# A change to a kernel

A Trainium2 kernel in raw Bass. Each change is traced through the code before it is run; then its result is given, and at the end why.

## The inputs

The reference program's inputs, by name, type and shape:

~~~text
r_bottom_mlp_out: float32 [2048, 128]
ids: int32 [2048, 27]
tbl_0: float32 [1000, 128]
tbl_1: float32 [12500, 128]
tbl_2: float32 [1000, 128]
tbl_3: float32 [1000, 128]
tbl_4: float32 [125000, 128]
tbl_5: float32 [1000, 128]
tbl_6: float32 [1250, 128]
tbl_7: float32 [1250, 128]
tbl_8: float32 [1000, 128]
tbl_9: float32 [1250, 128]
tbl_10: float32 [1000, 128]
tbl_11: float32 [12500, 128]
tbl_12: float32 [1000, 128]
tbl_13: float32 [12500, 128]
tbl_14: float32 [1000, 128]
tbl_15: float32 [1250, 128]
tbl_16: float32 [1250, 128]
tbl_17: float32 [1000, 128]
tbl_18: float32 [1000, 128]
tbl_19: float32 [12500, 128]
tbl_20: float32 [1250, 128]
tbl_21: float32 [1250, 128]
tbl_22: float32 [1250, 128]
tbl_23: float32 [12500, 128]
tbl_24: float32 [1000, 128]
tbl_25: float32 [1250, 128]
tbl_26: float32 [1000, 128]
W_top1: float32 [607, 512]
b_top1: float32 [512]
W_top2: float32 [512, 256]
b_top2: float32 [256]
W_top3: float32 [256, 1]
~~~

## The kernel

This version passes the check below. Parts that the changes do not touch are left out, as marked.

~~~python
import concourse.bass as bass
from concourse import mybir
from contextlib import ExitStack
BATCH, FEATURES, D = 2048, 27, 128
SMALL_VOCAB = 1000
ONEHOT_TABLES = 11
HALF, TILE = 256, 128
HALVES = BATCH // HALF
FIRST, LAST = 0, HALVES - 1
PAD = 32
GROUP = 4
# ... lines 12 to 20 stand in the diff
    return isinstance(i, int) and i == h
def slots(vocabs):
# ... lines 23 to 44 stand in the diff
    ACT = mybir.ActivationFunctionType
    gathered, onehot = slots([t.shape[0] for t in tables])
    NG, NO = len(gathered), len(onehot)
    VB = 8
    VP = SMALL_VOCAB // VB
    VP_A = VP // 16 * 16
    FQ = 4
    TQ = (NG + FQ - 1) // FQ
    RAWS = 5
    units = [tuple(range(q, min(q + 2, NO))) for q in range(0, NO, 2)]
# ... lines 55 to 57 left out
    HOT_SLOTS = 4
# ... lines 59 to 62 left out
    BUILD_BANKS, GRAM_BANKS = 2, 4
# ... lines 64 to 67 left out
    def nth(*use):
        return plan.index(use)
# ... lines 70 to 74 left out
        return a == parts_of(parts[a][0])[-1]
    def inside_before(a):
        return len([b for b in range(a) if not ends_unit(b)])
    EARLY = 2
    JT = TILE // GROUP
    DUO = GROUP // 2
    STRIP = DUO * PAD
    GB = JT // 4
    GRAMS = 4
# ... lines 84 to 99 stand in the diff
        return use_1(i, M1 + M2)
    ctx = ExitStack()
    with ctx:
        def sb(name, shape, dt):
            return ctx.enter_context(nc.sbuf_tensor(name, shape, dt))
        def sem(name):
            return ctx.enter_context(nc.semaphore(name))
        KIB = 1024
        arena_at = (nc.sbuf_base + 31) // 32 * 32
        arena = sb("arena", [128, 20 * KIB // 4], fp32)
        weight_arena_at = (nc.sbuf_base + 31) // 32 * 32
        weight_arena = sb("weight_arena", [128, 14 * KIB // 4], fp32)
        def in_arena(name, shape, dt, at):
            return nc.alloc_sbuf_tensor_at(name, shape, dt, offset=arena_at + at)
        def in_weight_arena(name, shape, dt, at):
# ... lines 115 to 129 stand in the diff
        idx = sb("idx", [128, BATCH // TILE, FEATURES], i32)
        table = sb("table", [128, NO, 2, VB * D], fp32r)
        id_raw = sb("id_raw", [128, ID_SLOTS, 2, HALF], i32)
        hot = sb("hot", [128, HOT_SLOTS, VS, 2, HALF], fp32r)
        vocab_i = sb("vocab_i", [128, VB], i32)
        vocab = sb("vocab", [128, VB], fp32)
        ident = sb("ident", [128, 128], fp32)
        bot = sb("bot", [128, HALF], fp32)
        botT = sb("botT", [128, 2, HALF], fp32r)
        w1p = sb("w1p", [CHUNK, 2, 3, H1], fp32r)
        w1b = sb("w1b", [128, 2, H1], fp32r)
        w2s = sb("w2s", [128, M1, H2], fp32)
        w3s = sb("w3s", [128, M2], fp32)
        b1s = sb("b1s", [128, M1], fp32)
        b2s = sb("b2s", [128, M2], fp32)
        ps_build = [ctx.enter_context(nc.psum_tensor(f"ps_build{i}", [128, 512], fp32)) for i in range(BUILD_BANKS)]
        ps_gram = [ctx.enter_context(nc.psum_tensor(f"ps_gram{i}", [128, 1024], fp32)) for i in range(2)]
        ps_dense = [ctx.enter_context(nc.psum_tensor(f"ps_dense{i}", [128, 512], fp32)) for i in range(2)]
        consts_made = sem("consts_made")
        weights_in = sem("weights_in")
        idx_in = [sem(f"idx_in{s}") for s in range(2)]
        rows_in = [[sem(f"rows_in{t}_{u}") for u in range(TQ)] for t in range(2)]
        raw_in = [sem(f"raw_in{s}") for s in range(RAWS)]
# ... lines 153 to 159 stand in the diff
        weights_high = sem("weights_high")
        weights_low = sem("weights_low")
        loads_begun = sem("loads_begun")
        gathers_begun = sem("gathers_begun")
        hot_made = sem("hot_made")
        hot_used = sem("hot_used")
        built = sem("built")
        emb_done = sem("emb_done")
        grammed = [sem(f"grammed{b}") for b in range(2)]
        gram_dve = sem("gram_dve")
        gram_act = sem("gram_act")
        densed = sem("densed")
        bot_high = sem("bot_high")
        bot_low = sem("bot_low")
        pair_high = sem("pair_high")
# ... lines 175 to 180 stand in the diff
        id_shifted = sem("id_shifted")
        out_done = sem("out_done")
        WEIGHT_LOADS = 7
        TILE_OUT = 16 * GROUP
        def gram_piece(t, b):
            src = gram_banks[b][0:GM, 0:GB * DUO * PG].rearrange("p (g c) -> p c g", g=GB)
# ... lines 187 to 206 stand in the diff
            def load_idx(s, t0, t1):
                src = ids.rearrange("(t p) f -> p t f", p=TILE)
                sp.dma_start(idx[:, t0:t1, :], src[:, t0:t1, :]).then_inc(idx_in[s], 16)
            def load_ids(at, n):
                unit = units[n]
                src = ids_onehot[unit[0]:unit[-1] + 1, bass.ds(at, HALF)]
                s = n % ID_SLOTS
                sp.dma_start(id_raw[:, s, 0:len(unit), :],
                             src.unsqueeze(0).broadcast_to([128, len(unit), HALF])).then_inc(id_in[s], 16)
            def load_bottom(at):
                sp.dma_start(bot[:, :], bottom[:, bass.ds(at, HALF)]).then_inc(bot_in, 16)
            def load_table(q):
                src = tables[onehot[q]].rearrange("(p v) d -> p (v d)", v=VB)
                sp.dma_start(raw[0:VP_A, q % RAWS, :], src[0:VP_A, :]).then_inc(raw_in[q % RAWS], 16)
                sp.dma_start(raw[VP_A:VP, q % RAWS, :], src[VP_A:VP, :]).then_inc(raw_in[q % RAWS], 16)
            def store(i, at):
                sp.wait_ge(dense_act, (M2 + 1) * (i + 1))
                sp.sem_inc(loads_begun, 1)
                sp.dma_start(out[bass.ds(at, HALF), :].rearrange("b o -> o b"), y[:, :]).then_inc(out_done, 16)
            def next_ids(i, m, at, n):
                sp.wait_ge(hot_made, HOTS * i + parts_of(m)[-1] + 1)
                sp.sem_inc(loads_begun, 1)
                load_ids(at, n)
            def next_bottom(i, at):
                sp.wait_ge(bot_low, i)
                sp.sem_inc(loads_begun, 1)
                load_bottom(at)
            def write_gram(i, t):
                sp.wait_ge(gram_dve, GRAMS * i + 2 * (t + 1))
                sp.wait_ge(gram_act, GRAMS * i + 2 * (t + 1))
                sp.sem_inc(loads_begun, 1)
                for k in range(GROUP):
# ... lines 239 to 260 stand in the diff
                if more:
                    next_ids(i, 4, at + HALF, 1)
                    next_ids(i, 5, at + HALF, 2)
                    write_gram(i, 0)
                store(i - 1, at - HALF)
            load_idx(0, 0, 1)
            load_ids(0, 0)
            load_table(0)
            load_ids(0, 1)
# ... lines 270 to 273 left out
            load_idx(1, 1, BATCH // TILE)
            load_table(4)
            for q in range(RAWS, NO):
                sp.wait_ge(table_low, q - RAWS + 1)
                sp.sem_inc(loads_begun, 1)
# ... lines 279 to 286 left out
            next_ids(0, 3, HALF, 0)
            next_ids(0, 4, HALF, 1)
            next_ids(0, 5, HALF, 2)
            write_gram(0, 0)
            half(1, HALF)
            with sp.Fori(2, LAST) as i:
                half(i, sp.snap(i * HALF))
            half(LAST, LAST * HALF, False)
            store(LAST, LAST * HALF)
            sp.wait_ge(out_done, 16 * HALVES)
        @block.gpsimd
        def _(pool):
            nc.gpsimd.iota(vocab_i[:, :], pattern=[[1, VB]], base=0, channel_multiplier=VB).then_inc(consts_made, 1)
            nc.gpsimd.memset(ident[:, :], 0.0).then_inc(consts_made, 1)
            pool.wait_ge(consts_made, 2)
            nc.gpsimd.affine_select(out=ident[:, :], in_=ident[:, :], compare_op=ALU.not_equal, fill=1.0, base=0,
                                    pattern=[[-1, 128]], channel_multiplier=1).then_inc(consts_made, 1)
            def gather(i, t):
                for u in range(TQ):
                    if i > 0:
                        pool.wait_ge(built, BUILDS * (i - 1) + nth("tile", t, u) + 1)
                    pool.sem_inc(gathers_begun, 1)
                    for s in bank_slots(u):
                        f = gathered[s]
                        nc.gpsimd.indirect_dma_start(
                            rows[:, t, s * D:(s + 1) * D], None, tables[f],
# ... lines 313 to 317 left out
            for i in range(1, HALVES):
# ... lines 319 to 321 left out
        def _(dve):
            def low_part(dst, whole, high):
                return nc.vector.tensor_tensor(dst, whole, high.bitcast(fp32), ALU.subtract)
            def split_table(q):
                dve.wait_ge(table_high, q + 1)
                low_part(table[0:VP, q, LOW, :], raw[0:VP, q % RAWS, :], table[0:VP, q, HIGH, :]).then_inc(table_low, 1)
            def make_hot(i, a):
                n, v0 = parts[a]
                w = len(units[n])
                shifted = id_raw[0:VP, n % ID_SLOTS, 0:w, :].bitcast(fp32)
                if v0 == 0:
                    s = n % ID_SLOTS
                    per_half = len(range(s, len(units), ID_SLOTS))
                    dve.wait_ge(id_in[s], 16 * (per_half * i + n // ID_SLOTS + 1))
                    nc.vector.tensor_scalar(shifted, id_raw[0:VP, n % ID_SLOTS, 0:w, :], vocab[0:VP, 0:1], None,
                                            ALU.subtract).then_inc(id_shifted, 1)
                    dve.wait_ge(id_shifted, len(units) * i + n + 1)
                if a >= HOT_SLOTS or not is_half(i, FIRST):
                    h, used = (i, a - HOT_SLOTS) if a >= HOT_SLOTS else (i - 1, a - HOT_SLOTS + HOTS)
                    if ends_unit(used):
                        dve.wait_ge(built, BUILDS * h + nth("hot", parts[used][0]) + 1)
                    else:
                        dve.wait_ge(hot_used, HOTS_INSIDE * h + inside_before(used) + 1)
                for v in range(VS):
                    last = nc.vector.tensor_scalar(hot[0:VP, a % HOT_SLOTS, v, 0:w, :], shifted, float(v0 + v), None,
                                                   ALU.is_equal)
                last.then_inc(hot_made, 1)
            def empty_gram(i, t):
                if t == 0 and not is_half(i, FIRST):
                    dve.wait_ge(gram_out, TILE_OUT * 2 * i)
                if is_half(i, LAST):
                    dve.wait_ge(grammed[0], GRAMS * LAST + t + 1)
                    nc.vector.tensor_copy(*end_piece(t, 0)).then_inc(gram_dve, 1)
                else:
                    for n in range(2):
                        dve.wait_ge(grammed[0], GRAMS * i + 2 * t + n + 1)
                        nc.vector.tensor_copy(*gram_piece(t, 2 * n + 0)).then_inc(gram_dve, 1)
# ... lines 359 to 369 stand in the diff
            def split_weights():
                dve.wait_ge(weights_high, 1)
                low_part(w1p[:, LOW, :, :], w1p_raw[:, :, :], w1p[:, HIGH, :, :]).then_inc(weights_low, 1)
                dve.wait_ge(weights_high, 2)
                low_part(w1b[:, LOW, :], w1b_raw[:, :], w1b[:, HIGH, :]).then_inc(weights_low, 1)
            def half(i, more=True):
                for a in range(HOT_SLOTS, HOTS):
                    make_hot(i, a)
                    if a == HOT_SLOTS + 1:
                        bottom_low(i - 1)
                    if is_half(i, FIRST + 1) and a == HOTS - 4:
# ... lines 381 to 394 stand in the diff
            for n, unit in enumerate(units):
                for a in parts_of(n):
                    make_hot(FIRST, a)
                for q in unit:
                    split_table(q)
            grams(FIRST)
            half(1)
# ... lines 402 to 420 stand in the diff
            def split_table(q):
                act.wait_ge(raw_in[q % RAWS], 32 * (q // RAWS + 1))
                nc.scalar.copy(table[0:VP, q, HIGH, :], raw[0:VP, q % RAWS, :]).then_inc(table_high, 1)
            def split_weights(n):
                if n == 1:
                    act.wait_ge(weights_in, 16 * WEIGHT_LOADS)
                    nc.scalar.copy(w1p[:, HIGH, :, :], w1p_raw[:, :, :]).then_inc(weights_high, 1)
                if n == 3:
                    act.wait_ge(w1b_added, 1)
                    nc.scalar.copy(w1b[:, HIGH, :], w1b_raw[:, :]).then_inc(weights_high, 1)
                if n == 4:
                    act.wait_ge(weights_low, 2)
            def emb_hot(i, p):
# ... lines 434 to 436 left out
                src = build_at(s)[:, 0:n * HALF].rearrange("p (q b) -> p b q", q=n)
                f = NG + units[p][0]
                nc.scalar.copy(embT[:, :, f:f + n], src).then_inc(emb_done, 1)
            def emb_tile(i, t, u):
# ... lines 441 to 443 left out
                src = build_at(s)[:, 0:n * 128].rearrange("p (f b) -> p b f", f=n)
                nc.scalar.copy(embT[:, t * TILE:(t + 1) * TILE, u * FQ:u * FQ + n], src).then_inc(emb_done, 1)
            def empty_gram(i, t):
                if t == 0 and not is_half(i, FIRST):
                    act.wait_ge(gram_out, TILE_OUT * 2 * i)
                if is_half(i, LAST):
                    act.wait_ge(grammed[1], GRAMS * LAST + t + 1)
                    nc.scalar.copy(*end_piece(t, 1)).then_inc(gram_act, 1)
                else:
                    for n in range(2):
                        act.wait_ge(grammed[1], GRAMS * i + 2 * t + n + 1)
                        nc.scalar.copy(*gram_piece(t, 2 * n + 1)).then_inc(gram_act, 1)
# ... lines 456 to 470 stand in the diff
                bank = dense_at(i, w)[:, 0:HALF]
                nc.scalar.activation(h1[:, m, :], bank, ACT.Relu, bias=b1s[:, m:m + 1]).then_inc(h1_made, 1)
            def layer2(i, m):
                w = use_2(i, m)
                act.wait_ge(densed, DENSE * i + w + 1)
                nc.scalar.activation(h2[:, m, :], dense_at(i, w)[:, 0:HALF], ACT.Relu,
                                     bias=b2s[:, m:m + 1]).then_inc(dense_act, 1)
            def layer3(i):
                w = use_y(i)
                act.wait_ge(densed, DENSE * i + w + 1)
# ... lines 481 to 492 stand in the diff
                        emb_hot(i, use[1])
                        if is_half(i, FIRST + 1):
                            split_weights(use[1])
                    else:
                        emb_tile(i, use[1], use[2])
                    if use == ("hot", 0) and dense is not None:
# ... lines 499 to 506 stand in the diff
                    layer1(dense, 0)
                    layer1(dense, 1)
                emb_tile(i, 1, 2)
                if dense is not None:
                    layer1(dense, 2)
# ... lines 512 to 517 stand in the diff
            def half(i, dense):
                features(i, dense)
                first_tile(i, dense)
                second_rows(i, dense)
                empty_gram(i, 1)
            for q in range(4):
                split_table(q)
            emb_hot(FIRST, 0)
            split_table(4)
# ... lines 527 to 539 left out
            emb_hot(FIRST, 4)
            emb_tile(FIRST, 0, 3)
            emb_hot(FIRST, 5)
            for u in range(EARLY):
                emb_tile(FIRST, 1, u)
            first_tile(FIRST)
            second_rows(FIRST)
            empty_gram(FIRST, 1)
            half(1, 0)
# ... lines 549 to 562 stand in the diff
                layer2(LAST, m)
            layer3(LAST)
        @block.tensor
        def _(pe):
            def build_bank(i, s):
                same = [n for n in range(BUILDS) if banks[n] == banks[s]]
                if s > same[0]:
                    pe.wait_ge(emb_done, BUILDS * i + same[same.index(s) - 1] + 1)
                elif not is_half(i, FIRST):
                    pe.wait_ge(emb_done, BUILDS * (i - 1) + same[-1] + 1)
                    if banks[s] >= BUILD_BANKS:
                        pe.wait_ge(gram_dve, GRAMS * i)
                        pe.wait_ge(gram_act, GRAMS * i)
# ... lines 576 to 588 stand in the diff
                elif w < 2 + M1:
                    pe.wait_ge(h1_made, M1 * i + w - 1)
                else:
                    pe.wait_ge(dense_act, (M2 + 1) * i + 1)
                return dense_at(i, w)
            def onehot_unit(i, n):
                s = nth("hot", n)
                bank = build_bank(i, s)
                for a in parts_of(n):
                    v0 = parts[a][1]
                    if is_half(i, FIRST) and v0 == 0:
                        pe.wait_ge(table_low, units[n][-1] + 1)
                    pe.wait_ge(hot_made, HOTS * i + a + 1)
                    for q in range(len(units[n])):
                        for v in range(VS):
                            row = (v0 + v) * D
                            for bits in (HIGH, LOW):
                                last = nc.tensor.matmul(bank[:, q * HALF:(q + 1) * HALF],
                                                        table[0:VP, units[n][q], bits, row:row + D],
                                                        hot[0:VP, a % HOT_SLOTS, v, q, :],
                                                        start=(v0 == v == q == bits == 0),
                                                        stop=(v0 == VB - VS and v == VS - 1 and bits == LOW),
                                                        skip_group_check=True)
                    last.then_inc(built if ends_unit(a) else hot_used, 1)
            def transpose_tile(i, t, u):
                pe.wait_ge(rows_in[t][u], 16 * len(bank_slots(u)) * (i + 1))
                bank = build_bank(i, nth("tile", t, u))
                for f, s in enumerate(bank_slots(u)):
                    last = nc.tensor.transpose(bank[:, f * 128:(f + 1) * 128], rows[:, t, s * D:(s + 1) * D], ident[:, :])
                last.then_inc(built, 1)
            def pair_products(i, t):
                pe.wait_ge(emb_done, BUILDS * i + (BUILDS if t else BUILDS - TQ))
                for b in range(4):
                    if t == 1 and b % 2 == 0:
                        pe.wait_ge(gram_dve, GRAMS * i + b // 2 + 1)
                    if t == 1 and b % 2 == 1:
                        pe.wait_ge(gram_act, GRAMS * i + b // 2 + 1)
                    for g in range(GB):
                        for q in range(2):
                            at = t * TILE + (b * GB + g) * GROUP + q * DUO
                            x = embT[:, at:at + DUO, :]
                            last = nc.tensor.matmul(
                                gram_banks[b][STRIP * q:STRIP * q + GM - STRIP, g * DUO * PG:(g + 1) * DUO * PG],
                                x.rearrange("p k g -> p (k g)")[:, 0:GM - STRIP], x[:, :, 1:FEATURES],
                                start=True, stop=True, tile_position=(0, STRIP * q))
                    last.then_inc(grammed[b % 2], 1)
            def end_products(t):
                pe.wait_ge(emb_done, BUILDS * LAST + (BUILDS if t else BUILDS - TQ))
                for b in range(2):
                    for g in range(EB):
                        for k in range(GROUP):
                            x = embT[:, t * TILE + (b * EB + g) * GROUP + k, :]
                            last = nc.tensor.matmul(gram_banks[2 * t + b][PAD * k:PAD * k + PG, g * PG:(g + 1) * PG],
                                                    x[:, 0:PG], x[:, 1:FEATURES], start=True, stop=True,
                                                    tile_position=(0, PAD * k))
                    last.then_inc(grammed[b], 1)
            def split_product(bank, w, x, first=False, end=False):
                for m, (a, b) in enumerate(((HIGH, HIGH), (HIGH, LOW), (LOW, HIGH))):
                    last = nc.tensor.matmul(bank, w(a), x(b), start=(first and m == 0), stop=(end and m == 2))
                return last
            def layer1_bottom(i, m):
                if m == 0:
                    pe.wait_ge(bot_low, i + 1)
                if m == 0 and is_half(i, FIRST):
                    pe.wait_ge(weights_low, 2)
# ... lines 654 to 666 stand in the diff
                bank = dense_bank(i, w) if 0 in chunks else dense_at(i, w)
                cols = slice(m * 128, (m + 1) * 128)
                for c in chunks:
                    if m == 0:
                        pe.wait_ge(h1_made, M1 * i + c + 1)
                    last = nc.tensor.matmul(bank[:, 0:HALF], w2s[:, c, cols], h1[:, c, :], start=(c == 0), stop=(c == M1 - 1))
                if M1 - 1 in chunks:
                    last.then_inc(densed, 1)
            def layer3(i):
                bank = dense_bank(i, use_y(i))
                for c in range(M2):
                    pe.wait_ge(dense_act, (M2 + 1) * i + c + 1)
# ... lines 679 to 702 stand in the diff
                        onehot_unit(i, use[1])
                    else:
                        transpose_tile(i, use[1], use[2])
            def first_tile(i):
                if is_half(i, LAST):
                    end_products(0)
                else:
                    pair_products(i, 0)
            def second_rows(i, dense=None):
                if dense is not None:
                    for m in (0, 1):
                        layer1_bottom(dense, m)
                        layer1_pairs(dense, m)
                transpose_tile(i, 1, 2)
                if dense is not None:
                    for m in (2, 3):
                        layer1_bottom(dense, m)
# ... lines 720 to 725 stand in the diff
            def second_tile(i):
                if is_half(i, LAST):
                    end_products(1)
                else:
                    pair_products(i, 1)
            def half(i, dense):
                features(i)
                first_tile(i)
                second_rows(i, dense)
                second_tile(i)
            pe.wait_ge(consts_made, 3)
            features(FIRST)
            first_tile(FIRST)
            second_rows(FIRST)
            second_tile(FIRST)
            half(1, 0)
# ... lines 742 to 751 stand in the diff
                for m in range(M2):
                    layer2(LAST, m, chunks)
            layer3(LAST)
def kernel(**inputs):
    import numpy as _np
    import concourse.bacc as _bacc
    from concourse import mybir as _mybir
    from concourse.bass_utils import run_bass_kernel_spmd as _run
    nc = _bacc.Bacc("TRN2", target_bir_lowering=False, num_devices=1, dynamic_dma_scratch_size=4096)
    tables = [_np.asarray(inputs[f"tbl_{f}"]) for f in range(FEATURES)]
    ids = _np.asarray(inputs["ids"])
    w1 = _np.asarray(inputs["W_top1"])
# ... lines 764 to 775 stand in the diff
        "w_pairs": w_pairs.reshape(3 * CHUNK, H1),
        "w_bottom_b": w1[D + PAIRS:],
        "b1": _np.asarray(inputs["b_top1"]).reshape(H1 // 128, 128).T,
        "w2": _np.asarray(inputs["W_top2"]),
        "b2": _np.asarray(inputs["b_top2"]).reshape(H2 // 128, 128).T,
        "w3": _np.asarray(inputs["W_top3"]).reshape(H2 // 128, 128).T,
    }
    arrays, args = {}, {}
    def operand(name, a):
        a = _np.ascontiguousarray(a)
        arrays[name + "_dram"] = a
        return nc.dram_tensor(name + "_dram", a.shape, _mybir.dt.from_np(a.dtype), kind="ExternalInput").ap()
# ... lines 788 to 790 left out
    args["scratch"] = nc.dram_tensor("gram_dram", (2 * GROUP, PG, PG, TILE // GROUP), _mybir.dt.float32, kind="Internal").ap()
    args["out"] = nc.dram_tensor("y_dram", (BATCH, 1), _mybir.dt.float32, kind="ExternalOutput").ap()
# ... lines 793 to 795 left out
~~~

## The check

Each version is built for the chip and then run in the instruction-level simulator with its race detector on. The run must end, and the outputs must be finite and agree with the reference within bounds. A version can fail by a data race, a semaphore race, a deadlock, NaN or inf, wrong values, a read of memory that it has not written, or a refusal by the build. The simulator fills memory that was never written with NaN and refuses most reads of bytes that still belong to an earlier tile.

## Change 1, to the kernel above

~~~diff
--- before.py
+++ after.py
@@ -12,9 +12,11 @@
 J = HALF // GROUP
 PG = FEATURES - 1
 PAIRS = FEATURES * PG // 2
-CHUNK_AT = (0, 120, 231, 351)
-CHUNKS = tuple(b - a for a, b in zip(CHUNK_AT, CHUNK_AT[1:]))
-CHUNK = max(CHUNKS)
+CHUNKS = 3
+TRIOS = 8
+TRIO_AT = tuple(CHUNKS * u * (u + 1) // 2 for u in range(TRIOS + 1))
+REST = 17
+CHUNK = TRIO_AT[TRIOS] + REST
 H1, H2 = 512, 256
 HIGH, LOW = 0, 1
 def is_half(i, h):
@@ -23,22 +25,20 @@
     onehot = [f for f in range(FEATURES) if vocabs[f] == SMALL_VOCAB][:ONEHOT_TABLES]
     gathered = [f for f in range(FEATURES) if f not in onehot]
     return gathered, onehot
-def pair_rows(order):
-    rows = []
-    for f in range(1, FEATURES):
-        for g in range(f):
-            a, b = max(order[f], order[g]), min(order[f], order[g])
-            rows.append(D + a * (a - 1) // 2 + b)
-    return rows
-def pair_reads():
-    reads = []
-    for n in range(PG):
-        at = n * (n + 1) // 2
-        c = [at < edge for edge in CHUNK_AT[1:]].index(True)
-        cuts = (0, 16, n + 1) if n + 1 in (17, 19, 23) else (0, n + 1)
-        for a, b in zip(cuts, cuts[1:]):
-            reads.append((n, c, at - CHUNK_AT[c] + a, a, b))
-    return reads
+def rest_reads():
+    at = TRIO_AT[TRIOS]
+    return [(0, at, PG - 2, 0, 17), (1, at, PG - 2, 17, 25), (1, at + 8, PG - 1, 0, 9), (2, at, PG - 1, 9, 26)]
+def pair_of(c, p):
+    for u in range(TRIOS):
+        if TRIO_AT[u] <= p < TRIO_AT[u + 1]:
+            n, r = CHUNKS * u + c, p - TRIO_AT[u]
+            return (n, r) if r <= n else None
+    for rc, at, n, a, b in rest_reads():
+        if rc == c and at <= p < at + b - a:
+            return n, a + p - at
+def pair_row(order, n, r):
+    a, b = max(order[n + 1], order[r]), min(order[n + 1], order[r])
+    return D + a * (a - 1) // 2 + b
 def dlrm_tower(nc, bottom, ids, ids_onehot, tables, w_bottom_a, w_pairs, w_bottom_b, b1, w2, b2, w3, scratch, out):
     fp32, fp32r, i32 = mybir.dt.float32, mybir.dt.float32r, mybir.dt.int32
     ALU = mybir.AluOpType
@@ -84,16 +84,11 @@
     GM = STRIP + DUO * FEATURES - 1
     EB = JT // 2
     GR = (GROUP - 1) * PAD + PG
-    RB = 4
-    RG = (PG + RB - 1) // RB
     M1, M2 = H1 // 128, H2 // 128
-    reads = pair_reads()
-    SOME_READS = 8
-    CHUNK_READS = [len([r for r in reads if r[1] == c]) for c in range(3)]
+    PAIR_READS = TRIOS + len(rest_reads())
     DENSE = M1 + M2 + 1
-    TAIL = RG + 3
     def use_1(i, m):
-        return (TAIL if is_half(i, LAST) else 0) + m
+        return m
     def use_2(i, m):
         return use_1(i, M1 + m)
     def use_y(i):
@@ -115,15 +110,15 @@
             return nc.alloc_sbuf_tensor_at(name, shape, dt, offset=weight_arena_at + at)
         raw = in_arena("raw", [128, RAWS, VB * D], fp32, 0)
         gram = in_arena("gram", [GM, 2, DUO, PG, JT], fp32, 0)
-        gram_end = in_arena("gram_end", [GR, PG, J], fp32, 0)
-        packed = in_arena("packed", [J, GROUP, PAIRS], fp32, 13 * KIB // 2)
-        pairX = in_arena("pairX", [CHUNK, 3, HALF], fp32, 13 * KIB)
+        gram_end = in_arena("gram_end", [GR, 2, PG, JT], fp32, 0)
+        packed = in_arena("packed", [CHUNKS * JT, GROUP, CHUNK], fp32, 13 * KIB // 2)
+        pairX = in_arena("pairX", [CHUNK, 2 * GROUP, CHUNKS, JT], fp32, 13 * KIB)
         h2 = in_arena("h2", [128, M2, HALF], fp32, 16 * KIB)
         y = in_arena("y", [1, HALF], fp32, 18 * KIB)
         w1p_raw = in_weight_arena("w1p_raw", [CHUNK, 3, H1], fp32, 0)
         w1b_raw = in_weight_arena("w1b_raw", [128, H1], fp32, 6 * KIB)
         w1b_more = in_weight_arena("w1b_more", [128, H1], fp32, 12 * KIB)
-        pairT = in_weight_arena("pairT", [CHUNK, 2, 3, HALF], fp32r, 0)
+        pairT = in_weight_arena("pairT", [CHUNK, 2, 2 * GROUP, CHUNKS, JT], fp32r, 0)
         h1 = in_weight_arena("h1", [128, M1, HALF], fp32, 6 * KIB)
         embT = sb("embT", [128, HALF, FEATURES], fp32)
         rows = sb("rows", [128, 2, NG * D], fp32)
@@ -153,7 +148,7 @@
         id_in = [sem(f"id_in{s}") for s in range(ID_SLOTS)]
         bot_in = sem("bot_in")
         gram_out = sem("gram_out")
-        pairs_in = [sem(f"pairs_in{c}") for c in range(3)]
+        pairs_in = sem("pairs_in")
         table_high = sem("table_high")
         table_low = sem("table_low")
         w1b_added = sem("w1b_added")
@@ -175,6 +170,8 @@
         pair_low = sem("pair_low")
         h1_made = sem("h1_made")
         dense_act = sem("dense_act")
+        laid = sem("laid")
+        backed = sem("backed")
         pack_dve = sem("pack_dve")
         pack_act = sem("pack_act")
         dve_step = sem("dve_step")
@@ -187,20 +184,29 @@
             return gram[:, t].rearrange("p k n j -> p (k n) j")[:, :, b * GB:(b + 1) * GB], src
         def end_piece(t, b):
             src = gram_banks[2 * t + b][0:GR, 0:EB * PG].rearrange("p (g n) -> p n g", n=PG)
-            return gram_end[:, :, t * JT + b * EB:t * JT + (b + 1) * EB], src
+            return gram_end[:, t, :, b * EB:(b + 1) * EB], src
         gram_banks = [b[:, h * 512:(h + 1) * 512] for b in ps_gram for h in (0, 1)]
-        all_banks = ps_dense + gram_banks + ps_build
+        end_banks = [*ps_dense, gram_banks[2], gram_banks[3], *ps_build, gram_banks[0]]
+        laid_banks = [[gram_banks[2], gram_banks[3], gram_banks[0]], [*ps_build, gram_banks[0]]]
+        back_bank = gram_banks[1]
         def build_at(s):
             return (ps_build + gram_banks)[banks[s]]
         def dense_at(i, w):
-            ring = all_banks if is_half(i, LAST) else ps_dense
-            return ring[w % len(ring)]
-        def pack_pieces(u):
-            for n in range(u * RB, min((u + 1) * RB, PG)):
-                f = n + 1
-                at = f * (f - 1) // 2
-                src = dense_at(LAST, u)[0:J, (n % RB) * 128:(n % RB + 1) * 128]
-                yield packed[0:J, :, at:at + f], src.rearrange("p (k g) -> p k g", k=GROUP)[:, :, 0:f]
+            return end_banks[w] if is_half(i, LAST) else ps_dense[w % 2]
+        def laid_at(t, u):
+            bank = laid_banks[t][u // 4]
+            return bank[:, u % 4 * 128:(u % 4 + 1) * 128].rearrange("p (k r) -> p k r", k=GROUP)
+        def pack_trio(t, u):
+            n = TRIO_AT[u + 1] - TRIO_AT[u]
+            return packed[:, :, TRIO_AT[u]:TRIO_AT[u + 1]], laid_at(t, u)[0:CHUNKS * JT, :, 0:n]
+        def pack_rest(t, s):
+            c, at, n, a, b = rest_reads()[s]
+            part = slice(c * JT, (c + 1) * JT)
+            return packed[part, :, at:at + b - a], laid_at(t, TRIOS + (n - (PG - 2) != c))[part, :, a:b]
+        def pairs_back(t):
+            return back_bank[0:CHUNK, 0:GROUP * CHUNKS * JT].rearrange("p (k c j) -> p k c j", k=GROUP, c=CHUNKS)
+        def tile_groups(t):
+            return slice(t * GROUP, (t + 1) * GROUP)
         block = ctx.enter_context(nc.Block())
         @block.sync
         def _(sp):
@@ -239,22 +245,22 @@
                     row = k // DUO * STRIP + k % DUO * FEATURES
                     src = gram[row:row + PG, t, k % DUO, :, :].rearrange("p n j -> p (n j)")
                     sp.dma_start(scratch[t * GROUP + k, :, :, :].rearrange("r n j -> r (n j)"), src).then_inc(gram_out, 16)
-            def read_pairs(i, some):
-                if 0 in some:
-                    sp.wait_ge(gram_out, TILE_OUT * 2 * (i + 1))
-                    sp.sem_inc(loads_begun, 1)
-                src = scratch.rearrange("g r n j -> r g n j")
-                for s in some:
-                    n, c, p, a, b = reads[s]
-                    sp.dma_start(pairX[p:p + b - a, c, :].rearrange("p (g j) -> p g j", j=JT),
-                                 src[a:b, :, n, :]).then_inc(pairs_in[c], 16)
+            def read_pairs(i):
+                sp.wait_ge(gram_out, TILE_OUT * 2 * (i + 1))
+                sp.sem_inc(loads_begun, 1)
+                for u in range(TRIOS):
+                    p, n = TRIO_AT[u], TRIO_AT[u + 1] - TRIO_AT[u]
+                    src = scratch[:, 0:n, CHUNKS * u:CHUNKS * (u + 1), :].rearrange("g r n j -> r g (n j)")
+                    sp.dma_start(pairX[p:p + n].rearrange("p g c j -> p g (c j)"), src).then_inc(pairs_in, 16)
+                for c, p, n, a, b in rest_reads():
+                    sp.dma_start(pairX[p:p + b - a, :, c, :],
+                                 scratch[:, a:b, n, :].rearrange("g r j -> r g j")).then_inc(pairs_in, 16)
             def half(i, at, more=True):
                 next_ids(i, 0, at, 3)
                 write_gram(i - 1, 1)
                 next_ids(i, 1, at, 4)
-                read_pairs(i - 1, range(SOME_READS))
+                read_pairs(i - 1)
                 next_ids(i, 2, at, 5)
-                read_pairs(i - 1, range(SOME_READS, len(reads)))
                 if more:
                     next_ids(i, 3, at + HALF, 0)
                 next_bottom(i, at)
@@ -359,11 +365,18 @@
             def bottom_low(i):
                 dve.wait_ge(bot_high, i + 1)
                 low_part(botT[:, LOW, :], bot[:, :], botT[:, HIGH, :]).then_inc(bot_low, 1)
-            def pairs_low(i, c):
-                n = CHUNKS[c]
-                dve.wait_ge(pair_high, 3 * i + c + 1)
-                whole = dense_at(i, RG + c)[0:n, 0:HALF] if is_half(i, LAST) else pairX[0:n, c, :]
-                low_part(pairT[0:n, LOW, c, :], whole, pairT[0:n, HIGH, c, :]).then_inc(pair_low, 1)
+            def pairs_low(i, t):
+                dve.wait_ge(pair_high, 2 * i + t + 1)
+                g = tile_groups(t)
+                whole = pairs_back(t) if is_half(i, LAST) else pairX[:, g]
+                low_part(pairT[:, LOW, g], whole, pairT[:, HIGH, g]).then_inc(pair_low, 1)
+            def pack(t):
+                dve.wait_ge(laid, 3 * t + 1)
+                for u in range(0, TRIOS // 2):
+                    nc.vector.tensor_copy(*pack_trio(t, u))
+                dve.wait_ge(laid, 3 * t + 3)
+                nc.vector.tensor_copy(*pack_rest(t, 0))
+                nc.vector.tensor_copy(*pack_rest(t, 1)).then_inc(pack_dve, 1)
             def add_w1b():
                 dve.wait_ge(weights_in, 16 * WEIGHT_LOADS)
                 nc.vector.tensor_tensor(w1b_raw[:, :], w1b_raw[:, :], w1b_more[:, :], ALU.add).then_inc(w1b_added, 1)
@@ -381,14 +394,15 @@
                         add_w1b()
                 if is_half(i, FIRST + 1):
                     split_weights()
-                for c in range(3):
-                    pairs_low(i - 1, c)
-                grams(i, more)
-            def grams(i, more=True):
+                for t in range(2):
+                    pairs_low(i - 1, t)
+                if more:
+                    grams(i)
+            def grams(i):
                 for t in range(2):
                     empty_gram(i, t)
-                    for a in ((0, 1), (2, 3))[t] if more else ():
-                        make_hot(i + 1, a)
+                    make_hot(i + 1, 2 * t)
+                    make_hot(i + 1, 2 * t + 1)
             dve.wait_ge(consts_made, 1)
             nc.vector.tensor_copy(vocab[:, :], vocab_i[:, :]).then_inc(dve_step, 1)
             dve.wait_ge(dve_step, 1)
@@ -402,19 +416,18 @@
             with dve.Fori(2, LAST) as i:
                 half(i)
             half(LAST, False)
+            empty_gram(LAST, 0)
+            pack(0)
+            pairs_low(LAST, 0)
             bottom_low(LAST)
-            for u in range(0, RG, 2):
-                dve.wait_ge(densed, DENSE * LAST + u + 1)
-                for dst, src in pack_pieces(u):
-                    last = nc.vector.tensor_copy(dst, src)
-                last.then_inc(pack_dve, 1)
-            for c in range(3):
-                pairs_low(LAST, c)
+            empty_gram(LAST, 1)
+            pack(1)
+            pairs_low(LAST, 1)
         @block.scalar
         def _(act):
             def load_weights():
                 for dst, src in ((w1b_raw[:, :], w_bottom_a), (w1b_more[:, :], w_bottom_b),
-                                 (w1p_raw[:, :, :], w_pairs.rearrange("(c p) h -> p c h", c=3)),
+                                 (w1p_raw[:, :, :], w_pairs.rearrange("(c p) h -> p c h", c=CHUNKS)),
                                  (w2s[:, :, :], w2.rearrange("(c p) h -> p c h", p=128)),
                                  (w3s[:, :], w3), (b1s[:, :], b1), (b2s[:, :], b2)):
                     act.dma_start(dst, src).then_inc(weights_in, 16)
@@ -456,15 +469,22 @@
             def bottom_high(i):
                 act.wait_ge(bot_in, 16 * (i + 1))
                 nc.scalar.copy(botT[:, HIGH, :], bot[:, :]).then_inc(bot_high, 1)
-            def pairs_high(i, c):
-                n = CHUNKS[c]
+            def pairs_high(i, t):
+                g = tile_groups(t)
                 if is_half(i, LAST):
-                    act.wait_ge(densed, DENSE * i + RG + c + 1)
-                    whole = dense_at(i, RG + c)[0:n, 0:HALF]
+                    act.wait_ge(backed, t + 1)
+                    whole = pairs_back(t)
                 else:
-                    act.wait_ge(pairs_in[c], 16 * CHUNK_READS[c] * (i + 1))
-                    whole = pairX[0:n, c, :]
-                nc.scalar.copy(pairT[0:n, HIGH, c, :], whole).then_inc(pair_high, 1)
+                    act.wait_ge(pairs_in, 16 * PAIR_READS * (i + 1))
+                    whole = pairX[:, g]
+                nc.scalar.copy(pairT[:, HIGH, g], whole).then_inc(pair_high, 1)
+            def pack(t):
+                act.wait_ge(laid, 3 * t + 2)
+                for u in range(TRIOS // 2, TRIOS):
+                    nc.scalar.copy(*pack_trio(t, u))
+                act.wait_ge(laid, 3 * t + 3)
+                nc.scalar.copy(*pack_rest(t, 2))
+                nc.scalar.copy(*pack_rest(t, 3)).then_inc(pack_act, 1)
             def layer1(i, m):
                 w = use_1(i, m)
                 act.wait_ge(densed, DENSE * i + w + 1)
@@ -481,12 +501,8 @@
                 if not is_half(i, FIRST):
                     act.wait_ge(out_done, 16 * i)
                 bank = dense_at(i, w)[0:1, 0:HALF]
-                if is_half(i, LAST):
-                    nc.scalar.copy(y[:, :].rearrange("p (j k) -> p k j", k=GROUP),
-                                   bank.rearrange("p (k j) -> p k j", k=GROUP)).then_inc(dense_act, 1)
-                else:
-                    nc.scalar.copy(y[:, :].rearrange("p (t j k) -> p t k j", t=2, k=GROUP),
-                                   bank.rearrange("p (t k j) -> p t k j", t=2, k=GROUP)).then_inc(dense_act, 1)
+                nc.scalar.copy(y[:, :].rearrange("p (t j k) -> p t k j", t=2, k=GROUP),
+                               bank.rearrange("p (t k j) -> p t k j", t=2, k=GROUP)).then_inc(dense_act, 1)
             def features(i, dense=None):
                 for use in plan[0:BUILDS - TQ + EARLY]:
                     if use[0] == "hot":
@@ -499,8 +515,8 @@
                         bottom_high(dense)
             def first_tile(i, dense=None):
                 if dense is not None:
-                    for c in range(3):
-                        pairs_high(dense, c)
+                    for t in range(2):
+                        pairs_high(dense, t)
                 empty_gram(i, 0)
             def second_rows(i, dense=None):
                 if dense is not None:
@@ -512,6 +528,10 @@
                     layer1(dense, 3)
                     layer2(dense, 0)
                     layer2(dense, 1)
+                if is_half(i, LAST):
+                    bottom_high(LAST)
+                    pack(0)
+                    pairs_high(LAST, 0)
                 emb_tile(i, 1, 3)
                 if dense is not None:
                     layer3(dense)
@@ -549,14 +569,8 @@
             with act.Fori(2, LAST) as i:
                 half(i, i - 1)
             half(LAST, LAST - 1)
-            bottom_high(LAST)
-            for u in range(1, RG, 2):
-                act.wait_ge(densed, DENSE * LAST + u + 1)
-                for dst, src in pack_pieces(u):
-                    last = nc.scalar.copy(dst, src)
-                last.then_inc(pack_act, 1)
-            for c in range(3):
-                pairs_high(LAST, c)
+            pack(1)
+            pairs_high(LAST, 1)
             for m in range(M1):
                 layer1(LAST, m)
             for m in range(M2):
@@ -576,13 +590,8 @@
                 return build_at(s)
             def dense_bank(i, w):
                 if is_half(i, LAST):
-                    freed = w - len(all_banks)
-                    if w == 0:
-                        pe.wait_ge(dense_act, (M2 + 1) * i)
-                    if 0 <= freed < RG:
-                        pe.wait_ge(pack_act if freed % 2 else pack_dve, freed // 2 + 1)
-                    elif RG <= freed < TAIL:
-                        pe.wait_ge(pair_low, 3 * i + freed - RG + 1)
+                    if w < 2:
+                        pe.wait_ge(dense_act, (M2 + 1) * i - w)
                 elif w < 2:
                     if not is_half(i, FIRST):
                         pe.wait_ge(dense_act, (M2 + 1) * i - w)
@@ -654,13 +663,12 @@
                 split_product(dense_bank(i, use_1(i, m))[:, 0:HALF], lambda a: w1b[:, a, m * 128:(m + 1) * 128],
                               lambda b: botT[:, b, :], first=True)
             def layer1_pairs(i, m):
-                for c in range(3):
-                    n = CHUNKS[c]
-                    if m == 0:
-                        pe.wait_ge(pair_low, 3 * i + c + 1)
-                    last = split_product(dense_at(i, use_1(i, m))[:, 0:HALF],
-                                         lambda a: w1p[0:n, a, c, m * 128:(m + 1) * 128],
-                                         lambda b: pairT[0:n, b, c, :], end=(c == 2))
+                if m == 0:
+                    pe.wait_ge(pair_low, 2 * (i + 1))
+                bank = dense_at(i, use_1(i, m))[:, 0:HALF].rearrange("p (g j) -> p g j", j=JT)
+                for c in range(CHUNKS):
+                    last = split_product(bank, lambda a: w1p[:, a, c, m * 128:(m + 1) * 128],
+                                         lambda b: pairT[:, b, :, c, :], end=(c == CHUNKS - 1))
                 last.then_inc(densed, 1)
             def layer2(i, m, chunks=range(M1)):
                 w = use_2(i, m)
@@ -679,24 +687,26 @@
                     last = nc.tensor.matmul(bank[0:1, 0:HALF], w3s[:, c:c + 1], h2[:, c, :],
                                             start=(c == 0), stop=(c == M2 - 1))
                 last.then_inc(densed, 1)
-            def relayout():
-                pe.wait_ge(gram_dve, GRAMS * LAST + 2)
-                pe.wait_ge(gram_act, GRAMS * LAST + 2)
-                for u in range(RG):
-                    bank = dense_bank(LAST, u)
-                    for n in range(u * RB, min((u + 1) * RB, PG)):
-                        last = nc.tensor.transpose(bank[0:J, (n % RB) * 128:(n % RB) * 128 + GR], gram_end[0:GR, n, :],
+            def relayout(t):
+                pe.wait_ge(gram_dve, GRAMS * LAST + t + 1)
+                pe.wait_ge(gram_act, GRAMS * LAST + t + 1)
+                for b in range(3):
+                    for u in range(4 * b, min(4 * (b + 1), TRIOS + 2)):
+                        n = CHUNKS * u if u < TRIOS else PG - 2 - (u - TRIOS)
+                        rows_u = gram_end[:, t, n:min(n + CHUNKS, PG), :].rearrange("p n j -> p (n j)")
+                        m = rows_u.shape[1]
+                        last = nc.tensor.transpose(laid_banks[t][b][0:m, u % 4 * 128:u % 4 * 128 + GR], rows_u,
                                                    ident[0:GR, 0:GR])
-                    last.then_inc(densed, 1)
-            def pairs_back():
-                pe.wait_ge(pack_dve, (RG + 1) // 2)
-                pe.wait_ge(pack_act, RG // 2)
-                for c in range(3):
-                    bank = dense_bank(LAST, RG + c)
-                    for k in range(GROUP):
-                        last = nc.tensor.transpose(bank[0:CHUNKS[c], k * J:(k + 1) * J],
-                                                   packed[0:J, k, CHUNK_AT[c]:CHUNK_AT[c + 1]], ident[0:J, 0:J])
-                    last.then_inc(densed, 1)
+                    last.then_inc(laid, 1)
+            def pairs_home(t):
+                pe.wait_ge(pack_dve, t + 1)
+                pe.wait_ge(pack_act, t + 1)
+                if t == 1:
+                    pe.wait_ge(pair_low, 2 * LAST + 1)
+                m = CHUNKS * JT
+                for k in range(GROUP):
+                    last = nc.tensor.transpose(back_bank[0:CHUNK, k * m:(k + 1) * m], packed[:, k, :], ident[0:m, 0:m])
+                last.then_inc(backed, 1)
             def features(i):
                 for use in plan[0:BUILDS - TQ + EARLY]:
                     if use[0] == "hot":
@@ -720,6 +730,9 @@
                         layer1_pairs(dense, m)
                     for m in range(M2):
                         layer2(dense, m)
+                if is_half(i, LAST):
+                    relayout(0)
+                    pairs_home(0)
                 transpose_tile(i, 1, 3)
                 if dense is not None:
                     layer3(dense)
@@ -742,10 +755,12 @@
             with pe.Fori(2, LAST) as i:
                 half(i, i - 1)
             half(LAST, LAST - 1)
-            relayout()
-            pairs_back()
-            for m in range(M1):
-                layer1_bottom(LAST, m)
+            layer1_bottom(LAST, 0)
+            layer1_bottom(LAST, 1)
+            relayout(1)
+            layer1_bottom(LAST, 2)
+            layer1_bottom(LAST, 3)
+            pairs_home(1)
             for m in range(M1):
                 layer1_pairs(LAST, m)
             for chunks in (range(M1 - 1), [M1 - 1]):
@@ -764,12 +779,13 @@
     gathered, onehot = slots([t.shape[0] for t in tables])
     bottom = _np.asarray(inputs["r_bottom_mlp_out"])
     by_tile = bottom.reshape(2 * HALVES, TILE // GROUP, GROUP, D).transpose(3, 0, 2, 1).reshape(D, BATCH)
-    by_half = bottom.reshape(HALVES, J, GROUP, D).transpose(3, 0, 2, 1).reshape(D, BATCH)
     w_pairs = _np.zeros((3, CHUNK, H1), w1.dtype)
-    for c in range(3):
-        w_pairs[c, 0:CHUNKS[c]] = w1[pair_rows(gathered + onehot)[CHUNK_AT[c]:CHUNK_AT[c + 1]]]
+    for c in range(CHUNKS):
+        for p in range(CHUNK):
+            if pair_of(c, p) is not None:
+                w_pairs[c, p] = w1[pair_row(gathered + onehot, *pair_of(c, p))]
     layouts = {
-        "bottom": _np.concatenate([by_tile[:, 0:LAST * HALF], by_half[:, LAST * HALF:]], axis=1),
+        "bottom": by_tile,
         "ids": ids,
         "ids_onehot": ids[:, onehot].T,
         "w_bottom_a": w1[0:D],
~~~

### Trace

1. The hunks, in order.
   - Constants: `CHUNKS = 3`, `TRIO_AT`, `REST`, `CHUNK`; new `rest_reads`, `pair_of`, `pair_row`.
   - `PAIR_READS` replaces the read lists; `use_1` loses `TAIL`.
   - `gram_end`, `packed`, `pairX`, `pairT` are reshaped in the arenas.
   - `pairs_in` becomes one semaphore; `laid` and `backed` are new.
   - New bank maps: `end_banks`, `laid_banks`, `back_bank`, with pack helpers.
   - SP: `read_pairs` issues 12 DMAs at once.
   - DVE: `pairs_low` per tile, `pack`, and a new last-half order.
   - ACT: `pairs_high` per tile, `pack`, a `bottom_high(LAST)` move, one y layout.
   - PE: `dense_bank` waits, `layer1_pairs`, `relayout(t)`, `pairs_home(t)`, a new tail order.
   - Host: `by_tile` everywhere and padded `w_pairs`.

2. Layout numbers. `TRIO_AT` = 0, 3, 9, 18, 30, 45, 63, 84, 108, so `CHUNK` = 125. Do the rest pieces fill rows 108..124 for every c? c=0 gets 17 rows (n=24, r 0..16). c=1 gets 8 (n=24, r 17..24) at 108 and 9 (n=25, r 0..8) at 116. c=2 gets 17 (n=25, r 9..25). That is 51 = 25+26 pairs, each once. In the trios, row r of n=3u+c is kept for r<=n; the others have zero weights and finite gram values, since scratch holds all 26 by 26 entries.

3. Arena bytes. `gram` is 13312 B and `gram_end` 2·26·32·4 = 6656 B, exactly where `packed` starts. `packed` is 2000 B, ending at 8656. `pairX` is 3072 B from 13 KiB and ends at 16 KiB, where `h2` starts. `pairT` is 6144 B and ends where `h1` starts. Nothing new overlaps except `packed` with `gram`. Both engines run `empty_gram(LAST, 0)` before `pack(0)`, with a wait on `gram_out` at `TILE_OUT * 2 * LAST`, so the last DMA read of `gram` precedes the first write of `packed`.

4. Steady half i. `read_pairs(i)` follows `write_gram(i, 1)`, which waits `gram_dve` and `gram_act` at 4i+4. Could it overwrite `pairX` still being read for i-1? DVE does `pairs_low(i - 1, t)` before `grams(i)`, and ACT does `pairs_high` before `empty_gram(i, 0)`. Both readers are finished.
   `pairs_in`: 12 DMAs, wait 16·12·(i+1). The next batch starts only after ACT has passed that wait, so increments of two halves do not mix. Scratch is rewritten by `write_gram(i, 0)` only after `gram_dve` 4i+2, which follows `pairs_low(i - 1, 1)` and hence completed reads.

5. Steady dense stage. `pair_high` gets 2 per half; `pairs_low` waits 2i+t+1; PE waits `pair_low` 2(i+1). `pairT` is rewritten by ACT only after its `layer1(dense, 3)` of the half before waited on `densed`. The rhs `pairT[:, b, :, c, :]` is [125, 8, 32], matching the bank view of 256 columns, and K = 125 matches `w1p`. Column t·128+k·32+j equals `by_tile` order and the output unpacking, now for the last half as well.

6. Last half, tile 0 on PE. `end_products(0)` fills gram banks 0 and 1. `relayout(0)` waits 4·LAST+1 on both counters, then writes gram 2, 3, 0. Gram 0's copy is covered by `gram_dve`; gram 2 and 3 by the LAST-1 copies earlier in the same counters. Their use as build banks is covered by the `emb_done` wait in `end_products(0)`; the assignment in `banks` is left out, but `pair_products` already wrote all four gram banks at that point. `pairs_home(0)` writes gram 1, whose reader is under `gram_act`.

7. Contents. For u=7, `rows_u` is n 21..23, 96 columns, giving output [96, 122] at columns 384..505 of the second bank. The reads take r<24 for each k, inside the written columns. u=8 starts at n=24 with 64 rows; u=9 at n=23 with 96 rows. Rest reads: s=0 u8 c0 is n=24; s=1 u9 c1 is n=24; s=2 u8 c1 is n=25; s=3 u9 c2 is n=25. All four agree with `rest_reads`. `packed` has all 125 columns written on all 96 partitions before the transpose home, so `back_bank[0:125, 0:384]` is fully written.

8. PSUM sharing in `pack`. Trios 0..3 are read by DVE from the first bank, trios 4..7 by ACT from the second. Do the rest pieces meet? After `laid` 3t+3, DVE reads u8 partitions 0..31 and u9 partitions 32..63; ACT reads u8 partitions 32..63 and u9 64..95. Both are gram bank 0. DVE's s=1 and ACT's s=2 touch the same quadrant, and no wait orders them. The Trainium skill's PSUM page says that even ScalarE-read with VectorE-read on one bank and quadrant collides on the chip. No bytes are written there, so it is no data race in the ordinary sense. The outcome depends on whether the check counts read against read; this stays open.

9. Waiting cycle in the last half? ACT: `empty_gram(LAST, 0)`, layers of LAST-1, `bottom_high`, `pack(0)`, `pairs_high`, `emb_tile(1, 3)`. PE: layers of LAST-1, `relayout(0)`, `pairs_home(0)`, `transpose_tile(1, 3)`, `layer3`. DVE: `empty_gram`, `pack(0)`, `pairs_low`, `bottom_low`, `empty_gram(LAST, 1)`. `bottom_low` needs `bot_high`, issued before ACT's `pack(0)`; the bottom load needs `bot_low` at LAST, given in DVE's `half(LAST)`. Every wait points backwards; no cycle.

10. Tile 1. `end_products(1)` reuses gram 2 and 3 after `pairs_home(0)` waited both packs. `relayout(1)` uses the build banks after all embeddings and gram 0 after pack 0. `pairs_home(1)` waits `pair_low` 2·LAST+1 before reusing gram 1. `pack(1)` overwrites `packed` only after `laid`, which follows the transposes of tile 0 on PE; matmuls complete in program order.

11. Final dense banks: w 0..6 are dense 0, dense 1, gram 2, gram 3, build 0, build 1, gram 0. w=0 waits `dense_act` 3·LAST and w=1 3·LAST-1, matching the LAST-1 users w=6 and w=5. w=2 and 3 follow `relayout(1)`'s wait on 4·LAST+2. w=4..6 follow the pack waits at 2. Counts of `densed` run in w order 0..6. Open accumulation groups share no bank with the transposes between.

12. Weighing. Indices, counts and aliases hold. The riskiest new data access is `packed` over `gram`, closed by the `gram_out` wait in both engines' `empty_gram`. The remaining risk is the unordered read pair in gram bank 0, quadrant 1, which would count as a bank conflict if reads alone are reported. The forecast leans to a pass, with that as the main alternative.

Verdict before the run: it passes the check (chance of passing: 62 in 100).

### Result

The version failed with a data race.

~~~text
PsumBankConflict: PSUM bank conflict (core 0): Activation READ(ps_gram0) and the earlier DVE READ(ps_gram0) both use PSUM bank 2, partitions 32-63, and nothing orders them: the earlier instruction is DVE instruction #503 and engine Activation is only synchronized with DVE instructions through #497.
Prior Instruction I-1794 : DVE TensorCopy out=[dt.float32@packed_52_set+16108:[[500, 32], [125, 4], [1, 8]]] in=[dt.float32@ps_gram0_set+32913:[[1024, 32], [32, 4], [1, 8]]]  update:S[pack_dve]++1
Current Instruction I-2126 : ACT TensorCopy wait:S[laid]>=3 out=[dt.float32@packed_52_set+16116:[[500, 32], [125, 4], [1, 9]]] in=[dt.float32@ps_gram0_set+32768:[[1024, 32], [32, 4], [1, 9]]] 
~~~

## Trying a fix

Step 8 found it: DVE I-1794 is `pack_rest(0, 1)` (column 145 = 128 + 17), ACT I-2126 is `pack_rest(0, 2)` (column 0), both in bank 2, partitions 32-63. One engine must read that quadrant in both tiles; piece 1 therefore moves to ACT.

~~~diff
--- before.py
+++ after.py
@@ -376,6 +376,5 @@
                     nc.vector.tensor_copy(*pack_trio(t, u))
                 dve.wait_ge(laid, 3 * t + 3)
-                nc.vector.tensor_copy(*pack_rest(t, 0))
-                nc.vector.tensor_copy(*pack_rest(t, 1)).then_inc(pack_dve, 1)
+                nc.vector.tensor_copy(*pack_rest(t, 0)).then_inc(pack_dve, 1)
             def add_w1b():
                 dve.wait_ge(weights_in, 16 * WEIGHT_LOADS)
@@ -484,4 +483,5 @@
                     nc.scalar.copy(*pack_trio(t, u))
                 act.wait_ge(laid, 3 * t + 3)
+                nc.scalar.copy(*pack_rest(t, 1))
                 nc.scalar.copy(*pack_rest(t, 2))
                 nc.scalar.copy(*pack_rest(t, 3)).then_inc(pack_act, 1)
~~~

DVE now reads only partitions 0-31 of the rest bank and ACT only 32-95, in both tiles. Each engine still signals once per tile on its last copy, so `pairs_home` keeps its counts, and all four pieces are still packed. ACT already waits for `laid` at 3t+3 before piece 1. The first failure stopped the run in tile 0, so a later conflict in tile 1 or a wrong value may still be hidden; the printed waits show none. Chance of passing: 86 in 100.

The patched version passed the check.

The run confirms that the reported conflict is gone in the simulator; the patched version was not run on a chip. The patch cures the fault: the two packs share no quadrant of the rest bank, and no wait is added. "One engine must read that quadrant" is too strong, since a semaphore wait between the engines would also order the reads. It gives up the even split: ACT copies three rest pieces, DVE one.

## Why change 1 failed

The deciding rule comes from the message: a VectorE read and a ScalarE read of one PSUM bank and 32-partition quadrant need an order, even at different columns. The Trainium skill's PSUM page agrees: such overlapping reads raise `PSUM_COLLISION` and mostly return wrong data. A chip could copy wrong values whenever the two reads overlap in time; no chip run of this version is given. Before the change, `pack_pieces(u)` gave even u to DVE and odd u to ACT, each u in its own bank.

The trace in hindsight. Step 8 reached the exact pair, then left it open because "the outcome depends on whether the check counts read against read". It also called the pair "no data race in the ordinary sense". The skill page cited in that step counts reads against reads, so the finding should have decided the forecast. Step 12 reduced it to a remaining risk and named the `packed` over `gram` alias instead.

The new trios keep the engines apart, 0 to 3 in one bank and 4 to 7 in another; only the rest pieces share one.

Step 3's "Nothing new overlaps except `packed` with `gram`" is not exact: `gram_end`, at offset 0, also lies over `gram`, and both overlaps stood in the old code; the same `gram_out` wait covers them. The layout in step 2 and the rest reads in step 7 hold on a recount, and the patched version's pass shows that no other fault stops the check.

To carry over. When copies out of PSUM are split between VectorE and ScalarE, list bank and 32-partition quadrant for each piece, and treat two unordered reads of one bank and quadrant by the two engines as a fault, even if their columns differ.
